# A change to a kernel

A Trainium2 kernel in raw Bass. Each change is traced through the code before it is run; then its result is given, and at the end why.

## The inputs

From the reference program:

~~~python
kernel_name = 'mk_seq_preln_d2_jaxref_r8_c55f4f'
~~~

The reference program's inputs, by name, type and shape:

~~~text
L0_attn_x: float32 [4, 1024, 128]
L0_attn_Wq: float32 [128, 128]
L0_attn_bq: float32 [128]
L0_attn_Wk: float32 [128, 128]
L0_attn_bk: float32 [128]
L0_attn_Wv: float32 [128, 128]
L0_attn_bv: float32 [128]
L0_attn_Wo: float32 [128, 128]
L0_attn_bo: float32 [128]
L0_ffn_W1: float32 [8, 128, 512]
L0_ffn_b1: float32 [8, 512]
L0_ffn_W2: float32 [8, 512, 128]
L0_ffn_b2: float32 [8, 128]
L0_ffn_Wr: float32 [128, 8]
L0_ffn_br: float32 [8]
L0_ffn_gamma: float32 [128]
L0_ffn_beta: float32 [128]
L1_attn_W_qkv: float32 [384, 128]
L1_attn_b_qkv: float32 [384]
L1_attn_W_out: float32 [128, 128]
L1_attn_b_out: float32 [128]
L1_ffn_gate_w: float32 [8, 128]
L1_ffn_w_gate: float32 [8, 128, 176]
L1_ffn_w_up: float32 [8, 128, 176]
L1_ffn_w_down: float32 [8, 176, 128]
L1_ffn_sw_gate: float32 [128, 352]
L1_ffn_sw_up: float32 [128, 352]
L1_ffn_sw_down: float32 [352, 128]
~~~

## The kernel

This version passes the check below. Parts that the changes do not touch are left out, as marked.

~~~python
from contextlib import ExitStack
import numpy as np
import concourse.bass as bass
from concourse import mybir
ALU = mybir.AluOpType
ACT = mybir.ActivationFunctionType
AX = mybir.AxisListType.X
F32 = mybir.dt.float32
BF16 = mybir.dt.bfloat16
I32 = mybir.dt.int32
U32 = mybir.dt.uint32
P = 128
B, SEQ, D = 4, 1024, 128
H, HD = 16, 8
TOK = B * SEQ
NT = TOK // P
IB = SEQ // P
CT = 4
CW = CT * P
NCH = TOK // CW
CB = NCH // B
SPLIT = 3
TERMS = SPLIT * SPLIT
STACK = TERMS * HD
# ... lines 25 to 29 left out
KEEP = int(SEQ * 0.3)
QSCALE1 = 2.0 ** -34
SCALE1 = float(D) ** -0.5 / QSCALE1
SGN_KEEP = float(2 * KEEP - SEQ)
# ... lines 34 to 37 left out
SIDE = 0.5
GONE = -1.0e30
def tile_slots(eng, iters, tiles, tail, slot):
    for h in range(tiles):
        slot(0, h)
    with eng.Fori(1, iters) as it:
        for h in range(tiles):
            slot(it, h)
    for h in range(tail):
        slot(iters, h)
def lagged(it, h, lag, tiles, total):
    n = it * tiles + (h - lag)
    if isinstance(it, int) and not 0 <= n < total:
        return None
    return n
# ... lines 53 to 56 left out
def build(nc, inp, out):
    k = Core()
    with ExitStack() as ctx:
        def sb(name, shape, dt=F32):
            return ctx.enter_context(nc.sbuf_tensor(name, shape, dt))
        k.q_parts = nc.dram_tensor("q_parts", (SPLIT, B * D, SEQ), BF16, kind="Internal").ap()
        k.k_parts = nc.dram_tensor("k_parts", (SPLIT, B * D, SEQ), BF16, kind="Internal").ap()
        k.v_rows = [nc.dram_tensor("v_rows", (TOK, D), F32, kind="Internal").ap(),
                    nc.dram_tensor("v_ones", (TOK, H * (HD + 1)), F32, kind="Internal").ap()]
# ... lines 66 to 68 left out
        k.ident = sb("ident", [P, P])
# ... lines 70 to 101 left out
def setup(nc, k, inp):
    with ExitStack() as ctx:
        def sem(name):
            return ctx.enter_context(nc.semaphore(name))
# ... lines 106 to 108 left out
        turned = ctx.enter_context(nc.psum_tensor("turned", [P, 4, D], F32))
        turned_g = ctx.enter_context(nc.psum_tensor("turned_g", [P, E1 + E0 * FC0], F32))
        loaded, cleared, made = sem("su_loaded"), sem("su_cleared"), sem("su_made")
        pe_done, kept = sem("su_turned"), sem("su_kept")
# ... lines 113 to 138 left out
        def _(pool):
# ... lines 140 to 155 left out
            same = k.same_head[:, :].rearrange("p (h e) -> p h e", e=HD)
# ... lines 157 to 182 left out
def project(nc, k, layer, search):
    lead = layer == 1
    with ExitStack() as ctx:
        def sem(name):
            return ctx.enter_context(nc.semaphore(f"p{layer}_{name}"))
        def sb(name, shape, dt=F32):
            return ctx.enter_context(nc.sbuf_tensor(f"p{layer}_{name}", shape, dt))
        def ps(name, shape):
            return ctx.enter_context(nc.psum_tensor(f"p{layer}_{name}", shape, F32))
# ... lines 192 to 203 left out
        turned, xT_s, proj, q_s, k_s, v_s = (sem(x) for x in ("turned", "xT", "proj", "q", "k", "v"))
# ... lines 205 to 287 left out
        def _(act):
            with act.Fori(0, B) as b:
                for c in range(CB):
# ... lines 291 to 301 left out
                    act.activation(qf[c][:, :], q_ps[:, :], ACT.Identity, bias=k.bq[layer][:, 0:1],
                                   scale=QSCALE1 if lead else 1.0).then_inc(q_s, 1)
# ... lines 304 to 386 left out
def attention0(nc, k, ctxT):
    G = 4
    ITERS = B * (H // G)
    A = [(i, j, lo, min(lo + CW, (i + 1) * P)) for i in range(IB - 1, -1, -1) for lo in range(0, (i + 1) * P, CW) for j in range(G)]
    GROUPS = [(hf, kb, max(hf * CW, kb * P), (hf + 1) * CW) for hf in range(2) for kb in range((hf + 1) * IB // 2)]
# ... lines 392 to 396 left out
    with ExitStack() as ctx:
        def sem(name):
            return ctx.enter_context(nc.semaphore(f"a0_{name}"))
        def sb(name, shape, dt=F32):
            return ctx.enter_context(nc.sbuf_tensor(f"a0_{name}", shape, dt))
        qs, ks = sb("qs", [P, 3 * G * SEQ], BF16), sb("ks", [P, 3 * G * SEQ], BF16)
# ... lines 403 to 405 left out
        parts, left = sb("parts", [G * IB, SPLIT, P], BF16), sb("left", [G * IB, P])
        eT = sb("eT", [P, 4, G, CW])
# ... lines 408 to 410 left out
        O = [ctx.enter_context(nc.psum_tensor(f"a0_O{i}", [P, CW], F32)) for i in range(2)]
        extra = ctx.enter_context(nc.psum_tensor("a0_extra", [P, CW], F32))
        ones_s, kones_s, kq_in, v_in, max_in = sem("ones"), sem("kones"), sem("kq_in"), sem("v_in"), sem("max_in")
        score_s, max_s, top_s, turn_s, part_s = sem("score"), sem("max"), sem("top"), sem("turn"), sem("part")
        sturn_s, e_done, pv, oc, den_s, rden_s, ctx_s, vx_s = (
            sem(x) for x in ("sturn", "exp", "pv", "o_copied", "den", "rden", "ctx", "vx"))
        block = ctx.enter_context(nc.Block())
        def run(slot, lead=None):
# ... lines 419 to 444 left out
        before = lambda it: None if it is None or (isinstance(it, int) and it == 0) else it - 1
        half = lambda x: (x % 3) * (G * SEQ)
# ... lines 447 to 452 left out
        def _(sp):
            def load(x):
                for u in range(SPLIT):
                    for y in range(SPLIT):
                        rows = slice((u * SPLIT + y) * HD, (u * SPLIT + y + 1) * HD)
# ... lines 458 to 490 left out
        def _(pe):
            def slot(it, p):
# ... lines 493 to 505 left out
                if live(it):
                    hf, kb, lo, hi = GROUPS[p // G]
# ... lines 508 to 519 left out
                if live(xv) and (p - PV_LAG) % G == 0:
                    gi = ((p - PV_LAG) % NB_) // G
                    hf, kb, lo, hi = GROUPS[gi]
# ... lines 523 to 554 left out
        def _(act):
            def slot(it, p):
                if live(it):
                    hf, kb, lo, hi = GROUPS[p // G]
# ... lines 559 to 569 left out
        def _(pool):
# ... lines 571 to 592 left out
            pool.memset(vxv[:, :, :, HD:HD + 1], 1.0).then_inc(ones_s, 1)
            pool.wait_ge(ones_s, 2)
            pool.wait_ge(v_in, 16)
# ... lines 596 to 598 left out
            with pool.Fori(1, ITERS - 1) as it:
                step(it)
            step(ITERS - 1)
            normalize(ITERS - 1, 1)
        @block.vector
        def _(dve):
            dve.memset(qs[64:P, :], 0.0)
            dve.memset(ks[64:P, :], 1.0)
            dve.memset(mx[:, 1, :], GONE).then_inc(kones_s, 1)
            def slot(it, p):
                x = topped(it, p, TOPAT)
                if x is not None:
                    dve.wait_ge(max_s, NA * x + NA)
                    if not (isinstance(x, int) and x == 0):
# ... lines 613 to 615 left out
                if x is not None:
# ... lines 617 to 620 left out
                    dve.tensor_reduce(mx[:, lo // CW, j * IB + i:j * IB + i + 1], S[r % 3][:, 0:hi - lo], AX, ALU.max).then_inc(max_s, 1)
                turned = extra[0:G * IB, 0:P]
                x = topped(it, p, TURNAT + 1)
                if x is not None:
                    dve.wait_ge(turn_s, x + 1)
                    if not (isinstance(x, int) and x == 0):
                        dve.wait_ge(max_in, 16 * SPLIT * x)
                    dve.tensor_scalar(parts[:, 0, :], turned, -1.0, None, ALU.mult).then_inc(part_s, 1)
                x = topped(it, p, TURNAT + 2)
                if x is not None:
                    dve.wait_ge(part_s, 4 * x + 1)
                    dve.scalar_tensor_tensor(left[:, :], turned, -1.0, parts[:, 0, :], ALU.mult, ALU.subtract).then_inc(part_s, 1)
                x = topped(it, p, TURNAT + 3)
                if x is not None:
                    dve.wait_ge(part_s, 4 * x + 2)
                    dve.tensor_copy(parts[:, 1, :], left[:, :]).then_inc(part_s, 1)
                x = topped(it, p, TURNAT + 4)
                if x is not None:
                    dve.wait_ge(part_s, 4 * x + 3)
                    dve.tensor_tensor(parts[:, 2, :], left[:, :], parts[:, 1, :], ALU.subtract).then_inc(part_s, 1)
                for at, hf, y in ((COPY1, 1, before(it)), (COPY0, 0, it)):
                    if p == at and live(y):
                        dve.wait_ge(pv, NG * y + (FIRST_HALF if hf == 0 else NG))
                        if not (isinstance(y, int) and y == 0):
                            dve.wait_ge(ctx_s, 2 * y + hf - 1)
                        dve.tensor_copy(num[:, hf, :], O[hf][:, :]).then_inc(oc, 1)
                for at, hf, y in ((RDEN1, 1, before(it)), (RDEN0, 0, it)):
                    if at <= p < at + RSTEPS and live(y):
                        if p == at:
                            dve.wait_ge(den_s, 2 * y + hf + 1)
                        cols = slice((p - at) * CW // RSTEPS, (p - at + 1) * CW // RSTEPS)
# ... lines 652 to 654 left out
            run(slot, dve)
def out_project0(nc, k, ctxT):
    G = H // 4
    with ExitStack() as ctx:
        def sem(name):
            return ctx.enter_context(nc.semaphore(f"o0_{name}"))
        cT = [ctx.enter_context(nc.sbuf_tensor(f"o0_cT{c}", [P, G, CW], F32)) for c in range(CB)]
        y_ps = [ctx.enter_context(nc.psum_tensor(f"o0_y{c}", [P, CT, D], F32)) for c in range(CB)]
        cT_s, y_s, x_s = sem("cT"), sem("y"), sem("x")
        block = ctx.enter_context(nc.Block())
        @block.scalar
        def _(act):
            with act.Fori(0, B) as b:
                for c in range(CB):
                    n = b * CB + c
                    act.wait_ge(y_s, n + 1)
                    act.activation(cT[c][:, :, :], ctxT[:, bass.ds(b * G, G), c * CW:(c + 1) * CW], ACT.Copy).then_inc(cT_s, 1)
        @block.tensor
        def _(pe):
            for c in range(CB):
                pe.nop().then_inc(y_s, 1)
            with pe.Fori(0, B) as b:
# ... lines 677 to 686 left out
        def _(dve):
            for c in range(CB):
                dve.nop().then_inc(x_s, 1)
            with dve.Fori(0, B) as b:
                for c in range(CB):
# ... lines 692 to 694 left out
                    dve.tensor_tensor(k.x[:, at, :], y_ps[c][:, :, :], k.x[:, at, :], ALU.add).then_inc(x_s, 1)
def out_project(nc, k, layer, ctx_all):
    with ExitStack() as ctx:
        def sem(name):
            return ctx.enter_context(nc.semaphore(f"o{layer}_{name}"))
        def sb(name, shape, dt=F32):
            return ctx.enter_context(nc.sbuf_tensor(f"o{layer}_{name}", shape, dt))
# ... lines 702 to 705 left out
        c_s, turned, cT_s, y_s, x_s = (sem(x) for x in ("c", "turned", "cT", "y", "x"))
        block = ctx.enter_context(nc.Block())
        @block.gpsimd
        def _(pool):
            with pool.Fori(0, NCH) as n:
                pool.wait_ge(turned, n)
                pool.tensor_copy(c_in[:, :, :], ctx_all[:, bass.ds(n * CT, CT), :]).then_inc(c_s, 1)
        @block.tensor
        def _(pe):
            with pe.Fori(0, NCH) as n:
                pe.wait_ge(c_s, n + 1)
                pe.wait_ge(cT_s, n)
                for t in range(CT):
                    mm = pe.transpose(cT_ps[:, t * P:(t + 1) * P], c_in[:, t, :], k.ident[:, :])
                mm.then_inc(turned, 1)
# ... lines 721 to 723 left out
                    pe.matmul(y_ps[:, t, :], cT[:, t * P:(t + 1) * P], k.wo[layer][:, :], start=True, stop=False)
                    mm = pe.matmul(y_ps[:, t, :], k.ones[0:1, :], k.bo_row[layer][:, :], start=False, stop=True)
                mm.then_inc(y_s, 1)
        @block.scalar
        def _(act):
            with act.Fori(0, NCH) as n:
                act.wait_ge(turned, n + 1)
                act.wait_ge(y_s, n)
                act.activation(cT[:, :], cT_ps[:, :], ACT.Copy).then_inc(cT_s, 1)
        @block.vector
        def _(dve):
            with dve.Fori(0, NCH) as n:
                dve.wait_ge(y_s, n + 1)
# ... lines 737 to 747 stand in the diff
        def sb(name, shape, dt=F32):
            return ctx.enter_context(nc.sbuf_tensor(f"a1_{name}", shape, dt))
        qs, ks = sb("qs", [STACK, 2 * H * P], BF16), sb("ks", [STACK, H * SEQ], BF16)
        v = sb("v", [P, IB, H * (HD + 1)])
        signs = sb("signs", [P, 3, SEQ], BF16)
        sgn = [sb(f"sgn{i}", [P, H]) for i in range(2)]
        thr1 = sb("thr1", [P, H])
        z = sb("z", [P, 8, SEQ])
        zmax, nmx = sb("zmax", [P, H]), sb("nmx", [P, H])
        near = sb("near", [P, 2, SEQ])
        side, shifted, rank = sb("side", [P, H]), sb("shifted", [P, H]), sb("rank", [P, H])
        miss2, nscale = sb("miss2", [P, 1]), sb("nscale", [P, 1])
        tiny, less1 = sb("tiny", [P, 1]), sb("less1", [P, 1])
        cand = sb("cand", [P, 2, 8 * SEGS])
# ... lines 762 to 775 stand in the diff
        T = ctx.enter_context(nc.psum_tensor("a1_T", [P, SEQ], F32))
# ... lines 777 to 793 stand in the diff
        @block.sync
        def _(sp):
            parts = [(x, y, slice((x * SPLIT + y) * HD, (x * SPLIT + y + 1) * HD)) for x in range(SPLIT) for y in range(SPLIT)]
            def load_q(it):
# ... lines 798 to 878 stand in the diff
            def slot(it, h):
                n = lagged(it, h, 0, H, TOTAL)
                if n is not None:
                    act.wait_ge(s_done, n + 1)
                    act.activation(signs[:, h % 2, :], S[h % 2][:, :], ACT.Sign, bias=first[:, bass.ds(n, 1)],
                                   accum_out=sgn[0][:, h:h + 1]).then_inc(cnt1, 1)
                if lagged(it, h, C2, H, TOTAL) is not None:
                    l, hl = nth(it, h, C2), (h - C2) % H
# ... lines 887 to 920 stand in the diff
            pool.memset(less1[:, :], -1.0).then_inc(pool_const, 1)
# ... lines 922 to 931 stand in the diff
                    if not (isinstance(it, int) and n < 2):
                        pool.wait_ge(top_s, n - 1)
                    pool.tensor_tensor(near[:, h % 2, :].bitcast(I32), side[:, one].bitcast(I32).broadcast_to([P, SEQ]),
                                       z[:, h % 8, :].bitcast(I32), ALU.subtract).then_inc(near_s, 1)
                    pool.wait_ge(shifted_s, n + 1)
                    pool.tensor_tensor(rank[:, one], sgn[1][:, one], shifted[:, one], ALU.mult).then_inc(rank_s, 1)
                if lagged(it, h, CUTL, H, TOTAL) is not None:
                    l, hl = nth(it, h, CUTL), (h - CUTL) % H
                    one = slice(hl, hl + 1)
# ... lines 941 to 947 stand in the diff
                dve.memset(odd2[:, j:j + 1], float((2 * j + 1) ** 2) - MISS ** 2)
            for j in range(8):
                dve.memset(upto8[:, j:j + 1], float(j))
            dve.memset(fail[:, :], 0.0)
            dve.memset(O[:, :], 0.0)
            dve.memset(half[:, :], 0.5).then_inc(const, 1)
            dve.wait_ge(const, 1)
            def selection(zj):
                dve.tensor_copy(work[:, :], zj)
                dve.drain()
                with dve.Fori(0, ROUNDS):
                    dve.max(last8[:, :], work[:, :])
# ... lines 960 to 970 left out
            def general(j, h0, l0):
                flag = dve.value_load(flags[0:1, bass.ds(j, 1)].bitcast(I32), min_val=0, max_val=2 ** 31 - 1)
                zj = z[:, bass.ds(h0 % 8 + j, 1), :].rearrange("p o s -> p (o s)")
                with dve.If(flag > 0):
                    dve.wait_ge(e_done, l0 + j + 1)
                    dve.wait_ge(cut_s, l0 + j + 1)
                    at = cut[:, bass.ds(h0 + j, 1)]
                    dve.tensor_scalar(work[:, :], zj, at, None, ALU.is_gt, ALU.add, accum_out=more[:, :])
                    dve.tensor_scalar(tied[:, :], zj, at, None, ALU.is_equal, ALU.add, accum_out=ties[:, :])
                    dve.drain()
                    dve.tensor_scalar(lack[:, :], more[:, :], -1.0, float(KEEP), ALU.mult, ALU.add)
                    dve.drain()
                    dve.tensor_scalar(last8[:, :], upto8[:, :], lack[:, :], 6.0, ALU.is_lt, ALU.mult)
                    dve.tensor_scalar(fit[:, 0:1], lack[:, :], 1.0, None, ALU.is_ge)
                    dve.drain()
                    dve.tensor_scalar(last8[:, :], last8[:, :], -5.0, None, ALU.add)
# ... lines 987 to 989 left out
                    dve.scalar_tensor_tensor(fit[:, 2:3], ties[:, :], lack[:, :], fit[:, 1:2], ALU.is_ge, ALU.mult)
                    dve.drain()
                    dve.scalar_tensor_tensor(work[:, :], tied[:, :], 2.0, work[:, :], ALU.is_equal, ALU.add)
                    dve.tensor_scalar(fail[:, 0:1], fit[:, 2:3], -1.0, 1.0, ALU.mult, ALU.add)
# ... lines 994 to 1009 left out
                    dve.tensor_copy(at, half[:, :])
                    dve.drain()
            def slot(it, h):
                n, has1, has2, has3, has4 = (lagged(it, h, lag, H, TOTAL) for lag in (0, C2, TOPL, EDGE, FLAG))
                at = lambda lag: (nth(it, h, lag), (h - lag) % H, slice((h - lag) % H, (h - lag) % H + 1))
                (l1, h1, one1), (l2, h2, _), (l3, h3, one3), (l4, h4, one4) = at(C2), at(TOPL), at(EDGE), at(FLAG)
                quarter = lambda g: near[:, h2 % 2, g * SW:(g + 1) * SW]
                found, mine, ranked = cand[:, h2 % 2, :], cand[:, h3 % 2, :], best[:, h3 % 2, :]
                picks = lagged(it, h, PICK, H, TOTAL) is not None
                if picks:
                    l, hl, one = at(PICK)
                    check = hl % 4 == 0
                    if check:
                        dve.wait_ge(flag_p, it * QD + (h - PICK) // 4 + 1)
                        dve.tensor_scalar(flags[:, :], FL, float(P), None, ALU.add, ALU.add, accum_out=flag_sum[:, :]).then_inc(flag_v, 1)
                if has3 is not None:
# ... lines 1026 to 1031 stand in the diff
                    dve.max(ranked[:, 0:8], mine).then_inc(sort_s, 1)
                if has4 is not None:
                    dve.wait_ge(edge_s, l4 + 1)
                    if picks and check:
                        dve.wait_ge(flag_v, it * QD + (h - PICK) // 4 + 1)
                    dve.tensor_scalar(matched[:, :], best[:, h4 % 2, :], edge[:, one4], None, ALU.is_equal, ALU.add,
                                      accum_out=same[:, one4]).then_inc(same_s, 1)
                elif picks and check:
                    dve.wait_ge(flag_v, it * QD + (h - PICK) // 4 + 1)
                if picks:
                    if check:
                        total = dve.value_load(flag_sum[0:1, 0:1].bitcast(I32), min_val=0, max_val=2 ** 31 - 1)
# ... lines 1044 to 1049 stand in the diff
                    dve.wait_ge(sort_s, 5 * l3 + 1)
# ... lines 1051 to 1057 stand in the diff
                if has2 is not None:
                    dve.max(found[:, 0:8], quarter(0))
                if has3 is not None:
                    dve.wait_ge(sort_s, 5 * l3 + 2)
                if has1 is not None:
                    dve.wait_ge(cnt2, l1 + 1)
                    dve.tensor_scalar(side[:, one1], sgn[1][:, one1], SGN_KEEP, -SIDE, ALU.is_ge, ALU.add).then_inc(side_s, 1)
                if has3 is not None:
                    dve.max(ranked[:, 8:16], rest[0][:, :]).then_inc(sort_s, 1)
                if has2 is not None:
                    dve.max(found[:, 8:16], quarter(1))
                if has3 is not None:
                    dve.wait_ge(sort_s, 5 * l3 + 3)
                if n is not None:
                    one = slice(h, h + 1)
                    dve.wait_ge(cnt1, n + 1)
                    dve.scalar_tensor_tensor(thr1[:, one], sgn[0][:, one], step[:, bass.ds(n, 1)], base1[:, bass.ds(n, 1)],
                                             ALU.mult, ALU.add).then_inc(thr1_s, 1)
                if has3 is not None:
                    dve.match_replace(rest[1][:, :], ranked[:, 8:16], rest[0][:, :], GONE).then_inc(sort_s, 1)
                if has2 is not None:
                    dve.max(found[:, 16:24], quarter(2))
                if has3 is not None:
                    dve.wait_ge(sort_s, 5 * l3 + 4)
                    dve.tensor_reduce(open_end[:, one3], mine.rearrange("p (g r) -> p g r", r=8)[:, :, 7], AX, ALU.max)
                    dve.max(ranked[:, 16:24], rest[1][:, :]).then_inc(sort_s, 1)
                if has2 is not None:
                    dve.max(found[:, 24:32], quarter(3)).then_inc(top_s, 1)
                if has3 is not None:
                    dve.wait_ge(rank_s, l3 + 1)
                    dve.wait_ge(sort_s, 5 * l3 + 5)
                    dve.scalar_tensor_tensor(hits[:, :], odd2[:, :], rank[:, one3], ranked, ALU.is_equal, ALU.mult,
                                             accum_out=edge[:, one3]).then_inc(edge_s, 1)
                if lagged(it, h, NL, H, TOTAL) is not None and ends(h, NL):
                    q, h0 = quad(it, h, NL), (h - NL - 3) % H
                    heads = OT[:, 0:P].rearrange("p (j c) -> p j c", c=32)
                    dve.wait_ge(ot, q + 1)
                    dve.reciprocal(rden[:, h0:h0 + 4], heads[:, :, HD]).then_inc(rd, 1)
                    dve.wait_ge(rd, q + 1)
                    dst = ctx_all.rearrange("p t (g c) -> p (t g) c", g=QD)[:, bass.ds(q, 1), :].rearrange("p o (j d) -> p (o j) d", d=HD)
# ... lines 1098 to 1104 stand in the diff
            return ctx.enter_context(nc.semaphore(f"f0_{name}"))
        def sb(name, shape, dt=F32):
            return ctx.enter_context(nc.sbuf_tensor(f"f0_{name}", shape, dt))
        xn = sb("xn", [P, NT, D])
        xT = sb("xT", [D, TOK])
        wr, br_row = sb("wr", [D, E0]), sb("br_row", [1, E0])
        gamma, beta = sb("gamma", [P, D]), sb("beta", [P, D])
        weight = sb("weight", [P, B, 2])
        expert = sb("expert", [1, 2 * B], U32)
        normalize_turn0(nc, k, xn, xT, wr, br_row, gamma, beta, inp)
        route0(nc, k, xn, wr, br_row, weight, expert)
        w1, w2 = sb("w1", [D, F0]), sb("w2", [P, FC0, D])
        b1, b2 = sb("b1", [P, FC0]), sb("b2", [1, D])
        hT = sb("hT", [P, FC0, SEQ])
        H_ps = [ctx.enter_context(nc.psum_tensor(f"f0_H{i}", [P, CW], F32)) for i in range(3)]
        Y_ps = [ctx.enter_context(nc.psum_tensor(f"f0_Y{i}", [P, CT, D], F32)) for i in range(CB)]
        w1_in, w2_in = sem("w1_in"), sem("w2_in")
        up, act_s, down, add_s = sem("up"), sem("gelu"), sem("down"), sem("add")
        UPS = FC0 * CB
        with nc.Block() as block:
            @block.sync
            def _(sp):
                with sp.Fori(0, 2 * B) as m:
# ... lines 1128 to 1134 left out
            def _(pe):
                with pe.Fori(0, B) as b:
                    for s in range(2):
                        m = b * 2 + s
                        pe.wait_ge(w1_in, 16 * m + 16)
                        for u in range(UPS):
# ... lines 1141 to 1145 left out
                            pe.matmul(H_ps[u % 3][:, :], w1[:, f * P:(f + 1) * P], xT[:, bass.ds(b * SEQ + c * CW, CW)],
# ... lines 1147 to 1158 left out
            def _(act):
                with act.Fori(0, 2 * B) as m:
                    ex = act.value_load(expert[0:1, bass.ds(m, 1)], min_val=0, max_val=E0 - 1)
                    act.drain()
                    act.activation(b1[:, :], k.b1T[:, bass.ds(ex * FC0, FC0)], ACT.Copy)
                    act.drain()
                    act.wait_ge(down, CB * m)
                    for u in range(UPS):
                        f, c = u // CB, u % CB
                        act.wait_ge(up, UPS * m + u + 1)
                        act.activation(hT[:, f, c * CW:(c + 1) * CW], H_ps[u % 3][:, :], ACT.Gelu,
                                       bias=b1[:, f:f + 1]).then_inc(act_s, 1)
            @block.vector
            def _(dve):
                with dve.Fori(0, B) as b:
                    for s in range(2):
                        m = b * 2 + s
                        for c in range(CB):
                            dve.wait_ge(down, CB * m + c + 1)
                            for t in range(CT):
# ... lines 1179 to 1181 left out
                                at = k_tile(xn, b * IB + i)
                                dve.scalar_tensor_tensor(at, Y_ps[c][:, t, :], weight[:, bass.ds(b, 1), s:s + 1].rearrange("p o s -> p (o s)"),
                                                         at, ALU.mult, ALU.add).then_inc(add_s, 1)
# ... lines 1185 to 1187 left out
def normalize_turn0(nc, k, xn, xT, wr, br_row, gamma, beta, inp):
    with ExitStack() as ctx:
        def sem(name):
            return ctx.enter_context(nc.semaphore(f"n0_{name}"))
        def sb(name, shape, dt=F32):
            return ctx.enter_context(nc.sbuf_tensor(f"n0_{name}", shape, dt))
# ... lines 1194 to 1197 left out
        loaded = sem("loaded")
        bn_s, aggr_s, var_s, std_s, rstd_s, st_s, xn_s, turned, xT_s = (
            sem(x) for x in ("bn", "aggr", "var", "std", "rstd", "st", "xn", "turned", "xT"))
        with nc.Block() as block:
# ... lines 1202 to 1210 left out
            def _(dve):
                with dve.Fori(0, NCH) as n:
# ... lines 1213 to 1218 left out
                    dve.tensor_scalar(var[:, :], mv[:, :, 1], LN_EPS, None, ALU.add).then_inc(var_s, 1)
# ... lines 1220 to 1222 left out
                    dve.wait_ge(turned, n)
                    for t in range(CT):
                        dve.tensor_scalar(st[:, t, :], k_tile(k.x, n * CT + t), mv[:, t, 0:1], rstd[:, t:t + 1],
                                          ALU.subtract, ALU.mult).then_inc(st_s, 1)
            @block.gpsimd
            def _(pool):
                with pool.Fori(0, NCH) as n:
# ... lines 1230 to 1233 left out
            def _(pe):
                with pe.Fori(0, B) as b:
                    for c in range(CB):
# ... lines 1237 to 1239 left out
                        for t in range(CT):
                            mm = pe.transpose(T_ps[c][:, t * P:(t + 1) * P], st[:, t, :], k.ident[:, :])
                        mm.then_inc(turned, 1)
            @block.scalar
            def _(act):
                with act.Fori(0, B) as b:
                    for c in range(CB):
# ... lines 1247 to 1249 left out
                        act.wait_ge(turned, n + 1)
                        act.activation(xT[:, bass.ds(n * CW, CW)], T_ps[c][:, :], ACT.Copy).then_inc(xT_s, 1)
def route0(nc, k, xn, wr, br_row, weight, expert):
    with ExitStack() as ctx:
        def sem(name):
            return ctx.enter_context(nc.semaphore(f"r0_{name}"))
        def sb(name, shape, dt=F32):
            return ctx.enter_context(nc.sbuf_tensor(f"r0_{name}", shape, dt))
# ... lines 1258 to 1260 left out
        mx, nmx, ex, den, rden, pr = sb("mx", [B, 1]), sb("nmx", [B, 1]), sb("ex", [B, E0]), sb("den", [B, 1]), sb("rden", [B, 1]), sb("pr", [B, E0])
# ... lines 1262 to 1311 left out
def norm_add0(nc, k, y, gamma, beta):
    with ExitStack() as ctx:
        def sem(name):
            return ctx.enter_context(nc.semaphore(f"l0_{name}"))
        def sb(name, shape, dt=F32):
            return ctx.enter_context(nc.sbuf_tensor(f"l0_{name}", shape, dt))
# ... lines 1318 to 1351 left out
def experts1(nc, k, inp, out):
# ... lines 1353 to 1355 left out
    PIECES = [(x, s, (P, F1B)[s]) for x in range(E1) for s in range(2)] + [(None, s, SW[s]) for s in range(SC)]
    NP_ = len(PIECES)
    GROUPS = E1 + 1
    last_piece = {x: i for i, (x, _, _) in enumerate(PIECES)}
    with ExitStack() as ctx:
        def sem(name):
            return ctx.enter_context(nc.semaphore(f"f1_{name}"))
        def sb(name, shape, dt=F32):
            return ctx.enter_context(nc.sbuf_tensor(f"f1_{name}", shape, dt))
# ... lines 1365 to 1372 left out
        mx, nmx, den, rden = sb("mx", [P, CT]), sb("nmx", [P, CT]), sb("den", [P, CT]), sb("rden", [P, CT])
# ... lines 1374 to 1386 left out
        bn_s, aggr_s, var_s, std_s, rstd_s, xn_s, turned, xT_s, log_s = (
# ... lines 1388 to 1405 left out
        with nc.Block() as block:
# ... lines 1407 to 1419 left out
            def _(pe):
                pe.wait_ge(loaded, 16 * len(loads))
                with pe.Fori(0, NCH) as n:
# ... lines 1423 to 1430 left out
                    def project_piece(i):
                        x, s, rows = PIECES[i]
# ... lines 1433 to 1439 left out
                    def sum_group(m):
# ... lines 1441 to 1443 left out
                        for t in range(CT):
                            for i in mine:
                                x, s, rows = PIECES[i]
# ... lines 1447 to 1451 left out
                    for m in range(GROUPS):
                        nxt = range(2 * m + 2, min(2 * m + 4, NP_)) if m < E1 - 1 else (range(2 * E1, NP_) if m == E1 - 1 else ())
# ... lines 1454 to 1473 left out
            def _(dve):
# ... lines 1475 to 1477 left out
                with dve.Fori(0, NCH) as n:
# ... lines 1479 to 1528 left out
                    def multiply(i):
                        x, s, rows = PIECES[i]
# ... lines 1531 to 1549 left out
                    for m in range(GROUPS):
                        nxt = range(2 * m + 2, min(2 * m + 4, NP_)) if m < E1 - 1 else (range(2 * E1, NP_) if m == E1 - 1 else ())
# ... lines 1552 to 1567 left out
~~~

## The check

Each version is built for the chip and then run in the instruction-level simulator with its race detector on. The run must end, and the outputs must be finite and agree with the reference within bounds. A version can fail by a data race, a semaphore race, a deadlock, NaN or inf, wrong values, a read of memory that it has not written, or a refusal by the build. The simulator fills memory that was never written with NaN and refuses most reads of bytes that still belong to an earlier tile.

## Change 1, to the kernel above

~~~diff
--- before.py
+++ after.py
@@ -737,11 +737,12 @@
                 at = bass.ds(n * CT, CT)
                 dve.tensor_tensor(k.x[:, at, :], y_ps[:, :, :], k.x[:, at, :], ALU.add).then_inc(x_s, 1)
 def attention1(nc, k, search, ctx_all):
-    QD = H // 4
+    QD, HALF = H // 4, H // 2
     ITERS, TOTAL = NT, NT * H
     first, step, base1 = search
     SEGS, WINDOW = 4, 24
     SW = SEQ // SEGS
+    PW = 3 * SEQ // 8
     with ExitStack() as ctx:
         def sem(name):
             return ctx.enter_context(nc.semaphore(f"a1_{name}"))
@@ -762,14 +763,15 @@
         rest = [sb(f"rest{i}", [P, 8 * SEGS]) for i in range(2)]
         best = sb("best", [P, 2, WINDOW])
         hits, matched, open_end = sb("hits", [P, WINDOW]), sb("matched", [P, WINDOW]), sb("open_end", [P, H])
-        edge, same, cut, twice, hidden = (sb(x, [P, H]) for x in ("edge", "same", "cut", "twice", "hidden"))
+        edge, same, cut, gap = (sb(x, [P, H]) for x in ("edge", "same", "cut", "gap"))
+        twice, hidden = sb("twice", [P, H]), sb("hidden", [P, H])
         odd2 = sb("odd2", [P, WINDOW])
         flags, flag_sum = sb("flags", [1, 4]), sb("flag_sum", [1, 1])
         work, tied, last8, half = sb("work", [P, SEQ]), sb("tied", [P, SEQ]), sb("last8", [P, 8]), sb("half", [P, 1])
         more, ties, lack, upto8 = sb("more", [P, 1]), sb("ties", [P, 1]), sb("lack", [P, 1]), sb("upto8", [P, 8])
         fit, fail, fail_t, failed = (sb(*x) for x in (("fit", [P, 3]), ("fail", [P, 32]), ("fail_t", [P, 32]), ("failed", [P, 1])))
-        e = sb("e", [P, 8, SEQ])
-        eT = sb("eT", [P, 4, SEQ])
+        e = sb("e", [P, 4, SEQ])
+        eT = sb("eT", [P, 8, SEQ])
         rden = sb("rden", [P, H])
         oT = sb("oT", [P, 2, P])
         S = [ctx.enter_context(nc.psum_tensor(f"a1_S{i}", [P, SEQ], F32)) for i in range(2)]
@@ -777,17 +779,18 @@
         O = ctx.enter_context(nc.psum_tensor("a1_O", [P, P], F32))
         OT = ctx.enter_context(nc.psum_tensor("a1_OT", [P, 256], F32))
         FL = OT[0:1, 192:196]
-        q_in, k_in, v_in = sem("q_in"), sem("k_in"), sem("v_in")
+        q_in, k_in, v_in = sem("q_in"), [sem("k_in0"), sem("k_in1")], sem("v_in")
         s_done, cnt1, cnt2, e_done = sem("scores"), sem("count1"), sem("count2"), sem("exp")
         const, thr1_s, z_s, nmx_s = sem("const"), sem("thr1"), sem("z"), sem("nmax")
         side_s, shifted_s, rank_s, near_s, top_s, sort_s, edge_s, cut_s, same_s, bad_s = (
             sem(x) for x in ("side", "shifted", "rank", "near", "top", "sort", "edge", "cut", "same", "bad"))
         pool_const = sem("pool_const")
-        flag_p, flag_v, picked = sem("flag_p"), sem("flag_v"), sem("picked")
+        flag_p, flag_v, gap_s, checked = sem("flag_p"), sem("flag_v"), sem("gap"), sem("checked")
+        picked, picked_p = sem("picked"), sem("picked_p")
         turned, copied = sem("turned"), sem("copied")
         pv, oc, ot, rd, normed = sem("pv"), sem("o_copied"), sem("o_turned"), sem("rden"), sem("normed")
         block = ctx.enter_context(nc.Block())
-        C2, EX, TOPL, EDGE, FLAG, PICK, TURN, PVL, OCL, OTL, NL = 1, 2, 2, 3, 4, 8, 9, 10, 11, 12, 13
+        C2, TOPL, EDGE, FLAG, EX, PICK, TURN, PVL, OCL, OTL, NL = 1, 2, 3, 4, 5, 8, 9, 10, 12, 13, 14
         nth = lambda it, h, lag: it * H + (h - lag)
         quad = lambda it, h, lag: it * QD + (h - lag - 3) // 4
         ends = lambda h, lag: h % 4 == (3 + lag) % 4
@@ -798,81 +801,100 @@
                 for x, y, rows in parts:
                     sp.dma_start(qs[rows, bass.ds((it % 2) * H * P, H * P)].rearrange("d (h t) -> d h t", h=H),
                                  k.q_parts[x, bass.ds((it // IB) * D, D), bass.ds((it % IB) * P, P)].rearrange("(h d) t -> d h t", d=HD)).then_inc(q_in, 16)
-            def load_kv(b):
+            def load_k(b, half):
                 for x, y, rows in parts:
-                    sp.dma_start(ks[rows, :].rearrange("d (h t) -> d h t", h=H),
-                                 k.k_parts[y, bass.ds(b * D, D), :].rearrange("(h d) t -> d h t", d=HD)).then_inc(k_in, 16)
+                    sp.dma_start(ks[rows, half * HALF * SEQ:(half + 1) * HALF * SEQ].rearrange("d (h t) -> d h t", h=HALF),
+                                 k.k_parts[y, bass.ds(b * D + half * HALF * HD, HALF * HD), :].rearrange("(h d) t -> d h t", d=HD)).then_inc(k_in[half], 16)
             def load_v(b):
                 sp.dma_start(v[:, :, :], k.v_rows[1][bass.ds(b * SEQ, SEQ), :].rearrange("(i p) c -> p i c", p=P)).then_inc(v_in, 16)
-            load_kv(0)
+            def reload_q(it):
+                sp.wait_ge(s_done, H * it + H)
+                sp.wait_ge(q_in, 16 * TERMS * (it + 2))
+                nxt = (it + 2) % NT
+                for x, y, rows in parts:
+                    sp.dma_start(qs[rows, bass.ds((it % 2) * H * P, H * P)].rearrange("d (h t) -> d h t", h=H),
+                                 k.q_parts[x, bass.ds((nxt // IB) * D, D), bass.ds((nxt % IB) * P, P)].rearrange("(h d) t -> d h t", d=HD)).then_inc(q_in, 16)
+            load_k(0, 0)
             load_q(0)
+            load_k(0, 1)
             load_v(0)
             sp.wait_ge(q_in, 16 * TERMS)
             load_q(1)
             with sp.Fori(0, B) as b:
-                with sp.Fori(0, IB) as i:
-                    it = b * IB + i
-                    sp.wait_ge(s_done, H * it + H)
-                    sp.wait_ge(q_in, 16 * TERMS * (it + 2))
-                    nxt = (it + 2) % NT
-                    for x, y, rows in parts:
-                        sp.dma_start(qs[rows, bass.ds((it % 2) * H * P, H * P)].rearrange("d (h t) -> d h t", h=H),
-                                     k.q_parts[x, bass.ds((nxt // IB) * D, D), bass.ds((nxt % IB) * P, P)].rearrange("(h d) t -> d h t", d=HD)).then_inc(q_in, 16)
-                nb = (b + 1) % B
-                load_kv(nb)
+                with sp.Fori(0, IB - 1) as i:
+                    reload_q(b * IB + i)
+                last, nb = b * IB + IB - 1, (b + 1) % B
+                sp.wait_ge(s_done, H * last + HALF)
+                sp.wait_ge(k_in[0], 16 * TERMS * (b + 1))
+                load_k(nb, 0)
+                reload_q(last)
+                sp.wait_ge(k_in[1], 16 * TERMS * (b + 1))
+                load_k(nb, 1)
                 sp.wait_ge(pv, QD * IB * (b + 1))
                 load_v(nb)
             sp.wait_ge(q_in, 16 * TERMS * (NT + 2))
-            sp.wait_ge(k_in, 16 * TERMS * (B + 1))
+            for half in range(2):
+                sp.wait_ge(k_in[half], 16 * TERMS * (B + 1))
             sp.wait_ge(v_in, 16 * (B + 1))
         @block.tensor
         def _(pe):
             pe.wait_ge(const, 1)
+            TURN_P, PV_P, OT_P, FLAG_P = TURN + 1, PVL + 1, OTL + 1, FLAG + 1
             def slot(it, h):
+                if lagged(it, h, TURN_P, H, TOTAL) is not None:
+                    l = nth(it, h, TURN_P)
+                    pe.wait_ge(picked, l + 1)
+                    pe.wait_ge(picked_p, l + 1)
+                    pe.wait_ge(copied, l)
+                    for kb in range(IB):
+                        mm = pe.transpose(T[:, kb * P:(kb + 1) * P], e[:, (h - TURN_P) % 4, kb * P:(kb + 1) * P], k.ident[:, :])
+                    mm.then_inc(turned, 1)
                 n = lagged(it, h, 0, H, TOTAL)
                 if n is not None:
                     if h == 0:
                         pe.wait_ge(q_in, 16 * TERMS * (it + 1))
-                        pe.wait_ge(k_in, 16 * TERMS * (it // IB + 1))
+                        pe.wait_ge(k_in[0], 16 * TERMS * (it // IB + 1))
+                    if h == HALF:
+                        pe.wait_ge(k_in[1], 16 * TERMS * (it // IB + 1))
                     if not (isinstance(it, int) and n < 2):
                         pe.wait_ge(z_s, n - 1)
                     qa = qs[:, bass.ds((it % 2) * H * P + h * P, P)]
                     for lo in range(0, SEQ, CW):
                         mm = pe.matmul(S[h % 2][:, lo:lo + CW], qa, ks[:, h * SEQ + lo:h * SEQ + lo + CW], start=True, stop=True)
                     mm.then_inc(s_done, 1)
-                if lagged(it, h, PVL, H, TOTAL) is not None and ends(h, PVL):
-                    hl = (h - PVL) % H
-                    g = hl // 4
-                    itl = it if h >= PVL else it - 1
-                    pe.wait_ge(copied, nth(it, h, PVL) + 1)
-                    pe.wait_ge(oc, quad(it, h, PVL))
-                    if g == 0:
-                        pe.wait_ge(v_in, 16 * (itl // IB + 1))
-                    for kb in range(IB):
+                for half, lag in enumerate((PV_P, PV_P + 1)):
+                    if lagged(it, h, lag, H, TOTAL) is None or not ends(h, lag):
+                        continue
+                    h0 = (h - lag - 3) % H
+                    if half == 0:
+                        pe.wait_ge(copied, nth(it, h, lag) + 1)
+                        if not (isinstance(it, int) and nth(it, h, lag) == 3):
+                            pe.wait_ge(oc, quad(it, h, lag))
+                        if h0 == 0:
+                            pe.wait_ge(v_in, 16 * ((it if h >= lag else it - 1) // IB + 1))
+                    for kb in range(half * IB // 2, (half + 1) * IB // 2):
                         for j in range(4):
-                            head = slice((4 * g + j) * (HD + 1), (4 * g + j + 1) * (HD + 1))
-                            mm = pe.matmul(O[32 * j:32 * j + HD + 1, :], v[:, kb, head], eT[:, j, kb * P:(kb + 1) * P],
+                            head = slice((h0 + j) * (HD + 1), (h0 + j + 1) * (HD + 1))
+                            mm = pe.matmul(O[32 * j:32 * j + HD + 1, :], v[:, kb, head], eT[:, h0 % 8 + j, kb * P:(kb + 1) * P],
                                            start=(kb == 0), stop=(kb == IB - 1))
-                    mm.then_inc(pv, 1)
-                if lagged(it, h, OTL, H, TOTAL) is not None and ends(h, OTL):
-                    q = quad(it, h, OTL)
+                    if half == 1:
+                        mm.then_inc(pv, 1)
+                if lagged(it, h, OT_P, H, TOTAL) is not None and ends(h, OT_P):
+                    q = quad(it, h, OT_P)
                     pe.wait_ge(oc, q + 1)
-                    pe.wait_ge(normed, q)
-                    pe.transpose(OT[:, 0:P], oT[:, ((h - OTL) // 4) % 2, :], k.ident[:, :]).then_inc(ot, 1)
-                if lagged(it, h, TURN, H, TOTAL) is not None:
-                    l = nth(it, h, TURN)
-                    pe.wait_ge(picked, l + 1)
-                    pe.wait_ge(copied, l)
-                    for kb in range(IB):
-                        mm = pe.transpose(T[:, kb * P:(kb + 1) * P], e[:, (h - TURN) % 8, kb * P:(kb + 1) * P], k.ident[:, :])
-                    mm.then_inc(turned, 1)
-                if lagged(it, h, FLAG, H, TOTAL) is not None and ends(h, FLAG):
-                    q, h0 = quad(it, h, FLAG), (h - FLAG - 3) % H
-                    pe.wait_ge(bad_s, nth(it, h, FLAG) + 1)
-                    pe.wait_ge(flag_v, q)
+                    if not (isinstance(it, int) and q == 0):
+                        pe.wait_ge(normed, q)
+                    latest = it * QD + (h - 1 - FLAG_P) // 4 + 1
+                    pe.wait_ge(flag_v, min(latest, TOTAL // 4) if isinstance(it, int) else latest)
+                    pe.transpose(OT[:, 0:P], oT[:, ((h - OT_P) // 4) % 2, :], k.ident[:, :]).then_inc(ot, 1)
+                if lagged(it, h, FLAG_P, H, TOTAL) is not None and ends(h, FLAG_P):
+                    q, h0 = quad(it, h, FLAG_P), (h - FLAG_P - 3) % H
+                    pe.wait_ge(bad_s, q + 1)
+                    if not (isinstance(it, int) and q == 0):
+                        pe.wait_ge(flag_v, q)
                     pe.matmul(FL, k.ones[:, 0:1], twice[:, h0:h0 + 4], start=True, stop=False)
                     pe.matmul(FL, k.ones[:, 0:1], hidden[:, h0:h0 + 4], start=False, stop=True).then_inc(flag_p, 1)
-            tile_slots(pe, ITERS, H, NL + 3, slot)
+            tile_slots(pe, ITERS, H, OT_P + 1, slot)
         @block.scalar
         def _(act):
             act.wait_ge(pool_const, 4)
@@ -887,34 +909,35 @@
                     act.wait_ge(z_s, l + 1)
                     act.activation(signs[:, 2, :], z[:, hl % 8, :], ACT.Sign, bias=tiny[:, :],
                                    accum_out=sgn[1][:, hl:hl + 1]).then_inc(cnt2, 1)
-                if lagged(it, h, FLAG, H, TOTAL) is not None:
-                    l, hl = nth(it, h, FLAG), (h - FLAG) % H
-                    act.wait_ge(same_s, l + 1)
-                    act.activation(twice[:, hl:hl + 1], same[:, hl:hl + 1], ACT.Square, bias=less1[:, :])
-                    act.activation(hidden[:, hl:hl + 1], edge[:, hl:hl + 1], ACT.Sign, bias=open_end[:, hl:hl + 1],
-                                   scale=-1.0).then_inc(bad_s, 1)
-                if lagged(it, h, EX, H, TOTAL) is not None:
-                    l, hl = nth(it, h, EX), (h - EX) % H
-                    act.wait_ge(nmx_s, l + 1)
-                    if not (isinstance(it, int) and l < 8):
-                        act.wait_ge(turned, l - 7)
-                    act.activation(e[:, hl % 8, :], z[:, hl % 8, :], ACT.Exp, bias=nmx[:, hl:hl + 1],
-                                   scale=SCALE1).then_inc(e_done, 1)
-                if lagged(it, h, TURN, H, TOTAL) is not None:
-                    l, hl = nth(it, h, TURN), (h - TURN) % H
-                    act.wait_ge(turned, l + 1)
-                    act.wait_ge(pv, it * QD + (h - TURN) // 4)
-                    act.activation(eT[:, hl % 4, :], T[:, :], ACT.Copy).then_inc(copied, 1)
                 if lagged(it, h, OCL, H, TOTAL) is not None and ends(h, OCL):
                     q = quad(it, h, OCL)
                     act.wait_ge(pv, q + 1)
                     if not (isinstance(it, int) and q < 2):
                         act.wait_ge(ot, q - 1)
                     act.activation(oT[:, ((h - OCL) // 4) % 2, :], O[:, :], ACT.Copy).then_inc(oc, 1)
+                if lagged(it, h, FLAG, H, TOTAL) is not None and ends(h, FLAG):
+                    q, h0 = quad(it, h, FLAG), (h - FLAG - 3) % H
+                    act.wait_ge(same_s, nth(it, h, FLAG) + 1)
+                    act.activation(twice[:, h0:h0 + 4], same[:, h0:h0 + 4], ACT.Square, bias=less1[:, :])
+                    act.wait_ge(gap_s, q + 1)
+                    act.activation(hidden[:, h0:h0 + 4], gap[:, h0:h0 + 4], ACT.Sign).then_inc(bad_s, 1)
+                if lagged(it, h, EX, H, TOTAL) is not None:
+                    l, hl = nth(it, h, EX), (h - EX) % H
+                    act.wait_ge(nmx_s, l + 1)
+                    if not (isinstance(it, int) and l < 4):
+                        act.wait_ge(turned, l - 3)
+                    act.activation(e[:, hl % 4, :], z[:, hl % 8, :], ACT.Exp, bias=nmx[:, hl:hl + 1],
+                                   scale=SCALE1).then_inc(e_done, 1)
+                if lagged(it, h, TURN, H, TOTAL) is not None:
+                    l, hl = nth(it, h, TURN), (h - TURN) % H
+                    act.wait_ge(turned, l + 1)
+                    if not (isinstance(it, int) and l < 8):
+                        act.wait_ge(pv, it * QD + (h - TURN) // 4 - 1)
+                    act.activation(eT[:, hl % 8, :], T[:, :], ACT.Copy).then_inc(copied, 1)
             tile_slots(act, ITERS, H, OCL + 1, slot)
         @block.gpsimd
         def _(pool):
-            CUTL = EDGE - C2
+            CUTL, PICKL = EDGE - C2, PICK - C2
             pool.memset(miss2[:, :], 2 * MISS).then_inc(pool_const, 1)
             pool.memset(nscale[:, :], -SCALE1).then_inc(pool_const, 1)
             pool.memset(tiny[:, :], 2.0 ** -120).then_inc(pool_const, 1)
@@ -922,10 +945,21 @@
             pool.wait_ge(pool_const, 4)
             def slot(it, h):
                 n = lagged(it, h, 0, H, TOTAL)
+                picks = lagged(it, h, PICKL, H, TOTAL) is not None
+                if picks:
+                    l, hp = nth(it, h, PICKL), (h - PICKL) % H
+                    pool.wait_ge(e_done, l + 1)
+                    pool.wait_ge(cut_s, l + 1)
+                    if hp % 4 == 0:
+                        pool.wait_ge(checked, it * QD + (h - PICKL) // 4 + 1)
                 if n is not None:
                     one = slice(h, h + 1)
                     pool.wait_ge(z_s, n + 1)
                     pool.tensor_tensor(nmx[:, one], zmax[:, one], nscale[:, :], ALU.mult).then_inc(nmx_s, 1)
+                if picks:
+                    pool.scalar_tensor_tensor(e[:, hp % 4, PW:], z[:, hp % 8, PW:], cut[:, hp:hp + 1], e[:, hp % 4, PW:],
+                                              ALU.is_ge, ALU.mult).then_inc(picked_p, 1)
+                if n is not None:
                     pool.wait_ge(cnt2, n + 1)
                     pool.tensor_tensor(shifted[:, one], sgn[1][:, one], miss2[:, :], ALU.add).then_inc(shifted_s, 1)
                     pool.wait_ge(side_s, n + 1)
@@ -941,7 +975,10 @@
                     pool.wait_ge(edge_s, l + 1)
                     pool.tensor_tensor(cut[:, one].bitcast(I32), side[:, one].bitcast(I32), edge[:, one].bitcast(I32),
                                        ALU.subtract).then_inc(cut_s, 1)
-            tile_slots(pool, ITERS, H, CUTL, slot)
+                    if ends(h, CUTL):
+                        h0 = hl - 3
+                        pool.tensor_tensor(gap[:, h0:h0 + 4], open_end[:, h0:h0 + 4], edge[:, h0:h0 + 4], ALU.subtract).then_inc(gap_s, 1)
+            tile_slots(pool, ITERS, H, PICKL, slot)
         @block.vector
         def _(dve):
             for j in range(WINDOW):
@@ -1026,6 +1063,8 @@
                     dve.wait_ge(top_s, l3 + 1)
                 if has1 is not None:
                     dve.wait_ge(thr1_s, l1 + 1)
+                    if not (isinstance(it, int) and l1 < 8):
+                        dve.wait_ge(picked_p, l1 - 7)
                     dve.tensor_scalar(z[:, h1 % 8, :], S[h1 % 2][:, :], thr1[:, one1], None, ALU.add, ALU.max,
                                       accum_out=zmax[:, one1]).then_inc(z_s, 1)
                 if has3 is not None:
@@ -1044,6 +1083,7 @@
                         with dve.If(total > 0):
                             with dve.Fori(0, 4) as j:
                                 general(j, hl, l)
+                        dve.nop().then_inc(checked, 1)
                     dve.wait_ge(e_done, l + 1)
                     dve.wait_ge(cut_s, l + 1)
                 if has3 is not None:
@@ -1051,7 +1091,7 @@
                 if has2 is not None:
                     dve.wait_ge(near_s, l2 + 1)
                 if picks:
-                    dve.scalar_tensor_tensor(e[:, hl % 8, :], z[:, hl % 8, :], cut[:, one], e[:, hl % 8, :],
+                    dve.scalar_tensor_tensor(e[:, hl % 4, 0:PW], z[:, hl % 8, 0:PW], cut[:, one], e[:, hl % 4, 0:PW],
                                              ALU.is_ge, ALU.mult).then_inc(picked, 1)
                 if has3 is not None:
                     dve.match_replace(rest[0][:, :], ranked[:, 0:8], mine, GONE).then_inc(sort_s, 1)
@@ -1098,7 +1138,7 @@
                     dve.tensor_tensor(dst, heads[:, :, 0:HD],
                                       rden[:, h0:h0 + 4].rearrange("p (j o) -> p j o", o=1).broadcast_to([P, 4, HD]),
                                       ALU.mult).then_inc(normed, 1)
-            tile_slots(dve, ITERS, H, NL + 4, slot)
+            tile_slots(dve, ITERS, H, NL + 1, slot)
 def experts0(nc, k, inp):
     with ExitStack() as ctx:
         def sem(name):
~~~

### Trace

1. Hunks in order.
 - Header: `HALF = 8`, `PW = 384`.
 - Buffers: new `gap` [P,16]; `e` goes from 8 to 4 slots, `eT` from 4 to 8.
 - Semaphores: `k_in` becomes two; `gap_s`, `checked`, `picked_p` are new. Lags: EX 2→5, OCL 12, OTL 13, NL 14.
 - sync: keys load in head halves; `reload_q` is factored out.
 - PE: TURN moves first at lag 10; PV is split over lags 11 and 12; OT is at lag 14 with a `flag_v` wait; FLAG is at lag 5.
 - ACT: FLAG works per quad from `gap`; EX and TURN use new slots and waits.
 - Pool: picks columns 384 on, at lag 7; writes `gap`.
 - DVE: waits on `picked_p` before writing `z`, increments `checked`, picks columns 0:384; the tail is NL+1.

2. Space and names. `e` and `eT` together stay at 12 slots of 4 KiB, and `gap` adds 64 bytes per partition. `half` is an SBUF tensor of the function, while sync uses it as a parameter and loop name and PE's `slot` as a loop name. Those are local, so `dve.memset(half[:, :], 0.5)` still names the tensor.

3. Keys. Half 0 of the next batch overwrites heads 0..7 after `sp.wait_ge(s_done, H * last + HALF)`: the eight readers are done. Half 1 follows `reload_q(last)`, which waits for `H * last + H`. PE waits for 144(b+1) on `k_in[0]` at h=0 and on `k_in[1]` at h=8. Each semaphore has one group of nine DMAs in flight, because SP waits for the earlier total first. The Trainium skill says only the full count means that data has landed, and full totals are what is awaited. Source row `b * D + half * HALF * HD` gives offsets 0 and 64, matching heads 0 and 8. Queries for last+1 are already loaded, so PE does not starve.

4. Values. The last quad of a batch ends PV at h=11 of the next iteration, and `v_in` is next awaited when h0=0, at h=14. SP can pass `pv` between them.

5. `e` with four slots; let s be the global slot. ACT in slot s writes head s-5 after `turned ≥ l-3`, so head s-9 must be transposed, which PE does at the start of slot s+1. Is that a cycle? PE slot s+1 needs `picked` for s-9 (DVE slot s-1), `picked_p` (Pool slot s-2) and `copied ≥ s-9` (ACT slot s-1). PE slot s itself needs z from DVE slot s-1 and `bad_s` from ACT slot s-1. All are earlier, so there is no cycle. That transpose follows both picks, so the slot is free of readers and writers.

6. `eT` with eight slots. Head l in quad Q overwrites l-8, in quad Q-2; the wait is `pv ≥ Q-1`, which covers it. At it=1, h=0 the head is 7 and the wait is 0. PV reads `h0 % 8 + j`, the same slots, after `copied` reaches the quad's last head.

7. Pool's pick at lag 7 and `checked`. At h=7 of it=0 it waits for `checked ≥ 1`, which comes in DVE slot 8. DVE slot 8 first waits for `flag_p ≥ 1`; PE does FLAG at h=8, after `bad_s ≥ 1` from ACT at h=7. That needs `same_s ≥ 4` (DVE slot 7) and `gap_s ≥ 1` (Pool slot 5). In general Pool's wait for `checked` in slot s reaches DVE slot s+1 up to its nop. Before the nop that DVE slot needs `picked_p ≥ s-7`, thus head s-8, from Pool slot s-1. DVE slot s needs `near_s` for s-2, from Pool slot s-2. Pool's slot s is never needed there.

8. If `general` runs, it also waits for `e_done` up to head s-4, ACT slot s+1. That EX needs the transpose of s-8 in PE slot s+2: `picked` from DVE slot s, `picked_p` from Pool slot s-1, `copied` through s-9 from ACT slot s. ACT's own z wait in slot s+1 is met by the z write, which DVE issues ahead of `general`. No cycle.

9. Does the nop signal too early? The skill warns that an increment on a nop is no completion signal. Here `general` ends in `dve.tensor_copy(at, half[:, :])` and `dve.drain()`, inside the `If`, so its writes to `cut` are finished. When the branch is skipped there is nothing to wait for. Lines 994 to 1009 are left out, but that drain ends the block.

10. `z` reuse. DVE in slot s writes head s-1 over s-9, after `picked_p ≥ s-8`; its own pick of s-9 was in slot s-1, ahead of the `match_replace` whose `sort_s` DVE waits for in that slot. The exponential of s-9 precedes that pick through `e_done`. Guard `l1 < 8` is right: at l1=8 the wait is 1.

11. Pool's and DVE's picks write columns 384:1024 and 0:384 of one slot, disjoint. Pool waits for `e_done` and `cut_s`, and reads its own 16 partitions per core, so the core-to-core warning does not bite. Operands are fp32 SBUF with a [P,1] scalar; no PSUM is touched. Whether Pool takes `scalar_tensor_tensor` the Trainium skill does not say; this is the remaining legality risk.

12. `gap`. Pool at h%4=1 has the quad's last head and waits for `edge_s`; `open_end` was reduced earlier on DVE. `Sign(open_end - edge)` equals the old expression. ACT reads after `gap_s ≥ q+1`. `bad_s` now counts quads, and PE waits for q+1: consistent.

13. OT bank. FL is written in slots h%4=0, OT in h%4=1. Can PE write FL in slot s while DVE still reads OT from slot s-3? PE slot s began by waiting for `picked` of head s-10, from DVE slot s-2, after that read. In the tail the last FLAG is h=4, and TURN runs to h=9, so the wait is present. OT against DVE's read of FL: at h=1 `latest` is 4it-1, exactly the FLAGs issued so far; at tail h=13 the minimum gives 128. OT against the previous OT read: `normed ≥ q`.

14. O. Half 0 (h%4=2) waits for `oc ≥ q`; half 1 comes next slot, start only at kb=0, each head in its own quadrant. Between halves PE writes only T and S, separate tensors, so accumulation survives. The copy waits for `pv ≥ q+1`, increment on half 1. `oT` parity: OCL at h=15 and OT at h=1 of the next iteration both give 0 for q even.

15. Tails. PE needs h=13 of 15 slots, ACT h=11 of 13, Pool h=6 of 7, DVE h=13 of 15. At tail h=3 Pool waits for `checked ≥ 128`; DVE gives it at h=4, fed by PE's FLAG at h=4 and ACT's at h=3. All counts close.

16. Weighing. No fault was found. The riskiest new access is Pool's read of `z` and `cut` for a quad that `general` may rewrite, closed by `pool.wait_ge(checked, ...)` behind the drain; Pool taking the new instruction is the chief doubt. The forecast is a pass.

Verdict before the run: it passes the check (chance of passing: 80 in 100).

### Result

The version was refused by the build.

~~~text
ValueError: I-7291: Engine Pool is invalid for TensorScalarPtr instruction. Must be DVE. A scalar_tensor_tensor runs only on the Vector engine (DVE), and the compiler refuses the program. Use nc.vector.scalar_tensor_tensor
  line 938, in attention1: @block.gpsimd
  line 981, in _: tile_slots(pool, ITERS, H, PICKL, slot)
  line 42, in tile_slots: slot(0, h)
  line 960, in slot: pool.scalar_tensor_tensor(e[:, hp % 4, PW:], z[:, hp % 8, PW:], cut[:, hp:hp + 1], e[:, hp % 4, PW:],
~~~

## Trying a fix

Steps 11 and 16 left this open as the legality doubt. I-7291 refuses line 960, the `pool.scalar_tensor_tensor` over `e[:, hp % 4, PW:]`, because its TensorScalarPtr form must run on DVE. The repair keeps Pool's share through two `tensor_tensor` instructions, with a semaphore between them.

~~~diff
--- before.py
+++ after.py
@@ -787,5 +787,5 @@
         pool_const = sem("pool_const")
         flag_p, flag_v, gap_s, checked = sem("flag_p"), sem("flag_v"), sem("gap"), sem("checked")
-        picked, picked_p = sem("picked"), sem("picked_p")
+        picked, picked_p, masked_p = sem("picked"), sem("picked_p"), sem("masked_p")
         turned, copied = sem("turned"), sem("copied")
         pv, oc, ot, rd, normed = sem("pv"), sem("o_copied"), sem("o_turned"), sem("rden"), sem("normed")
@@ -958,6 +958,8 @@
                     pool.tensor_tensor(nmx[:, one], zmax[:, one], nscale[:, :], ALU.mult).then_inc(nmx_s, 1)
                 if picks:
-                    pool.scalar_tensor_tensor(e[:, hp % 4, PW:], z[:, hp % 8, PW:], cut[:, hp:hp + 1], e[:, hp % 4, PW:],
-                                              ALU.is_ge, ALU.mult).then_inc(picked_p, 1)
+                    pool.tensor_tensor(z[:, hp % 8, PW:], z[:, hp % 8, PW:], cut[:, hp:hp + 1].broadcast_to([P, SEQ - PW]),
+                                       ALU.is_ge).then_inc(masked_p, 1)
+                    pool.wait_ge(masked_p, l + 1)
+                    pool.tensor_tensor(e[:, hp % 4, PW:], z[:, hp % 8, PW:], e[:, hp % 4, PW:], ALU.mult).then_inc(picked_p, 1)
                 if n is not None:
                     pool.wait_ge(cnt2, n + 1)
~~~

The comparison overwrites columns 384 on of `z` with 0 or 1, and the product then equals the fused one. Those columns have no later reader: the exponential precedes `e_done`, `general` precedes `checked`, DVE picks only columns 0:384, and reuse waits for `picked_p`. No SBUF is added, only one semaphore. The remaining doubts are whether Pool accepts `is_ge` in `tensor_tensor`, and a fault hidden behind the refusal. A pass is more likely than not. Chance of passing: 70 in 100.

The patched version was refused by the build.

~~~text
AssertionError: tensor_tensor on nc.gpsimd: is_ge with in0 dt.float32, in1 dt.float32 and out dt.float32 has no Pool-engine datapath: with a floating-point out the Pool engine runs only pow, or add, subtract and mult on floating-point inputs (neuron-cc: NCC_IBIR766 "the Pool engine only supports pow/add/subtract/mult for float TensorTensor", or NCC_IXCG966 / NCC_IXCG083 when in0 is a 32- or 64-bit integer); use nc.vector.tensor_tensor
  line 938, in attention1: @block.gpsimd
  line 983, in _: tile_slots(pool, ITERS, H, PICKL, slot)
  line 42, in tile_slots: slot(0, h)
  line 960, in slot: pool.tensor_tensor(z[:, hp % 8, PW:], z[:, hp % 8, PW:], cut[:, hp:hp + 1].broadcast_to([P, SEQ - PW]),
~~~

### A second try, on top of the first

The run shows that the first cause was right but its patch fell short: line 960 now carries the first try's own `tensor_tensor` with `is_ge`. The message says that Pool, with a floating-point out, runs only pow, or add, subtract and mult on floating-point inputs. So neither form of the comparison `z >= cut` can be issued from Pool on these operands, and the change set this off by moving columns `PW:` there. DVE must make that comparison. DVE already holds the scalar and waits for `e_done` and `cut_s`, so the repair gives its fused pick the full width again. Pool's pick and its handshakes `picked_p`, `checked` and `masked_p` then have no purpose, and Pool's tail is `CUTL`. The new `gap` instruction is a float subtract, which the message allows.

~~~diff
--- before.py
+++ after.py
@@ -743,5 +743,4 @@
     SEGS, WINDOW = 4, 24
     SW = SEQ // SEGS
-    PW = 3 * SEQ // 8
     with ExitStack() as ctx:
         def sem(name):
@@ -786,6 +785,5 @@
             sem(x) for x in ("side", "shifted", "rank", "near", "top", "sort", "edge", "cut", "same", "bad"))
         pool_const = sem("pool_const")
-        flag_p, flag_v, gap_s, checked = sem("flag_p"), sem("flag_v"), sem("gap"), sem("checked")
-        picked, picked_p, masked_p = sem("picked"), sem("picked_p"), sem("masked_p")
+        flag_p, flag_v, gap_s, picked = sem("flag_p"), sem("flag_v"), sem("gap"), sem("picked")
         turned, copied = sem("turned"), sem("copied")
         pv, oc, ot, rd, normed = sem("pv"), sem("o_copied"), sem("o_turned"), sem("rden"), sem("normed")
@@ -845,5 +843,4 @@
                     l = nth(it, h, TURN_P)
                     pe.wait_ge(picked, l + 1)
-                    pe.wait_ge(picked_p, l + 1)
                     pe.wait_ge(copied, l)
                     for kb in range(IB):
@@ -938,5 +935,5 @@
         @block.gpsimd
         def _(pool):
-            CUTL, PICKL = EDGE - C2, PICK - C2
+            CUTL = EDGE - C2
             pool.memset(miss2[:, :], 2 * MISS).then_inc(pool_const, 1)
             pool.memset(nscale[:, :], -SCALE1).then_inc(pool_const, 1)
@@ -946,21 +943,8 @@
             def slot(it, h):
                 n = lagged(it, h, 0, H, TOTAL)
-                picks = lagged(it, h, PICKL, H, TOTAL) is not None
-                if picks:
-                    l, hp = nth(it, h, PICKL), (h - PICKL) % H
-                    pool.wait_ge(e_done, l + 1)
-                    pool.wait_ge(cut_s, l + 1)
-                    if hp % 4 == 0:
-                        pool.wait_ge(checked, it * QD + (h - PICKL) // 4 + 1)
                 if n is not None:
                     one = slice(h, h + 1)
                     pool.wait_ge(z_s, n + 1)
                     pool.tensor_tensor(nmx[:, one], zmax[:, one], nscale[:, :], ALU.mult).then_inc(nmx_s, 1)
-                if picks:
-                    pool.tensor_tensor(z[:, hp % 8, PW:], z[:, hp % 8, PW:], cut[:, hp:hp + 1].broadcast_to([P, SEQ - PW]),
-                                       ALU.is_ge).then_inc(masked_p, 1)
-                    pool.wait_ge(masked_p, l + 1)
-                    pool.tensor_tensor(e[:, hp % 4, PW:], z[:, hp % 8, PW:], e[:, hp % 4, PW:], ALU.mult).then_inc(picked_p, 1)
-                if n is not None:
                     pool.wait_ge(cnt2, n + 1)
                     pool.tensor_tensor(shifted[:, one], sgn[1][:, one], miss2[:, :], ALU.add).then_inc(shifted_s, 1)
@@ -981,5 +965,5 @@
                         h0 = hl - 3
                         pool.tensor_tensor(gap[:, h0:h0 + 4], open_end[:, h0:h0 + 4], edge[:, h0:h0 + 4], ALU.subtract).then_inc(gap_s, 1)
-            tile_slots(pool, ITERS, H, PICKL, slot)
+            tile_slots(pool, ITERS, H, CUTL, slot)
         @block.vector
         def _(dve):
@@ -1066,6 +1050,4 @@
                 if has1 is not None:
                     dve.wait_ge(thr1_s, l1 + 1)
-                    if not (isinstance(it, int) and l1 < 8):
-                        dve.wait_ge(picked_p, l1 - 7)
                     dve.tensor_scalar(z[:, h1 % 8, :], S[h1 % 2][:, :], thr1[:, one1], None, ALU.add, ALU.max,
                                       accum_out=zmax[:, one1]).then_inc(z_s, 1)
@@ -1086,5 +1068,4 @@
                             with dve.Fori(0, 4) as j:
                                 general(j, hl, l)
-                        dve.nop().then_inc(checked, 1)
                     dve.wait_ge(e_done, l + 1)
                     dve.wait_ge(cut_s, l + 1)
@@ -1094,5 +1075,5 @@
                     dve.wait_ge(near_s, l2 + 1)
                 if picks:
-                    dve.scalar_tensor_tensor(e[:, hl % 4, 0:PW], z[:, hl % 8, 0:PW], cut[:, one], e[:, hl % 4, 0:PW],
+                    dve.scalar_tensor_tensor(e[:, hl % 4, :], z[:, hl % 8, :], cut[:, one], e[:, hl % 4, :],
                                              ALU.is_ge, ALU.mult).then_inc(picked, 1)
                 if has3 is not None:
~~~

No comparison remains on Pool in `attention1`, and the DVE form is the one that the starting kernel built with. `picked` again covers the whole row before PE transposes it, and `z` is reused only after an earlier pick on the same engine. Dropping waits adds no cycle; the new lags, the four slots of `e`, the `gap` path and the split PV stay. The risk is `general`, which indexes `e` or `z` in left-out lines, or another fault not yet reached by the build. Chance of passing: 80 in 100.

The patched version passed the check.

The run confirms that the patched version builds and passes the check; it was not run on a chip. The patch cures the fault and gives up Pool's share of the pick, columns 384 to 1023, so that overlap with DVE is gone. "DVE must make that comparison" says too much: the message speaks only of `tensor_tensor` on `nc.gpsimd`. The forecast's "indexes `e` or `z` in left-out lines" is partly a guess; `zj` reads `z` in a printed line. The patch still rests on left-out lines of `general`: neither whether they use `e` by its old slots nor whether the run entered that branch is shown. The removal of `checked` was not tested alone.

## Why change 1 failed

The first message gives the rule that decides the case: `scalar_tensor_tensor` runs only on the Vector engine. The second adds that Pool's `tensor_tensor` with a floating-point out takes pow, or add, subtract and mult on floating-point inputs, so the mask itself could not be made there in that form. Before the change, one `dve.scalar_tensor_tensor` picked all 1024 columns, and both rules were met.

On a chip. The build refuses this version, so no program exists and nothing reaches a chip.

The trace in hindsight. Steps 11 and 16 saw the doubt and weighed it too lightly. Step 11 called the instruction on Pool "the remaining legality risk", and step 16 still forecast a pass with it as "the chief doubt".

The printed code gave a warning, though not a proof: every other printed `scalar_tensor_tensor` stands on `dve`, while Pool's other printed compute calls are `memset`, `tensor_copy` and `tensor_tensor`. Those `tensor_tensor` calls use only `ALU.mult`, `ALU.add` and `ALU.subtract`, which was a warning for the first try as well.

Steps 7, 9 and 11 reason about `checked` and Pool's own pick, and no run tested that order: the first two versions were refused, and the patched version has neither. The pass does exercise the rest in the simulator, among it the four slots of `e`, the split PV and the `gap` path.

To carry over. When a change moves work from DVE to Pool, whole or in part, check first that Pool has both the instruction and its ALU operation for these dtypes. Pool takes no `scalar_tensor_tensor`, and its `tensor_tensor` takes `mult` but not `is_ge` on fp32 inputs with an fp32 output.
